# A change to a kernel

A Trainium2 kernel in raw Bass. Each change is traced through the code before it is run; then its result is given, and at the end why.

## The kernel

This version passes the check below. Parts that the changes do not touch are left out, as marked.

~~~python
from contextlib import ExitStack
import concourse.bass as bass
from concourse import mybir
from concourse.alu_op_type import AluOpType as ALU
F32 = mybir.dt.float32
F32R = mybir.dt.float32r
ACT = mybir.ActivationFunctionType
AX = mybir.AxisListType
P = 128
NB = 8
ROWS = 256
COLS = 512
BANK = 512
EPS = 1e-5
KEY_MASKED = -3.0e38
LOWEST = -3.4e38
TURN_LAG = 2
MIX_LAG = 4
SLOTS = 4
STAT_AT = (7, 9, 11, 13)
class Count:
    def __init__(self, sem, per, base=0):
        self.sem, self.per, self.base = sem, per, base
def wait(eng, count, b, k, back=0):
    value = b * count.per + (k - back * count.per + count.base)
    if not (isinstance(value, int) and value <= count.base):
        eng.wait_ge(count.sem, value)
def chain_value(b, count, done, chained):
    if "first" not in chained:
        return done
    return b * count.per + (done + chained["first"] - count.per)
def iterations(eng, run):
    run(0, True, False)
    with eng.Fori(1, NB) as b:
        run(b, False, False)
    run(NB, False, True)
def raw(ap):
    return ap.bitcast(F32)
def product(nc, out, lhs, rhs, start, stop):
    nc.tensor.matmul(out, lhs[0], rhs[0], start=start, stop=False)
    nc.tensor.matmul(out, lhs[0], rhs[1], start=False, stop=False)
    return nc.tensor.matmul(out, lhs[1], rhs[0], start=False, stop=stop)
def attention_stage(nc, name, x_in, x_out, kv_in, weights, cols, ident_dram, *, head_dim, queries,
                    keys, halves=1, norm=False, self_kv=False, kv_also_q=False, key_mask=None,
                    fixed_mask=None, score_mask=None, channel_out=False, v_row=None, out_row=None,
                    norm_out=False, res_in=None):
    cols_dram, at_col, n_cols = cols
    NG = weights["o"].shape[0] // P
    CH = NG * P
    OW = weights["o"].shape[1]
    G = P // head_dim
    H = NG * G
    NI = queries // P
    NJ = keys // P
    II = BANK // keys
    SPG = NI // II
    QW = II * P
    UPG = SPG * G
    U = UPG * NG
    S = SPG * NG
    TILES = min(G, 4)
    TW = P // TILES
    HPT = G // TILES
    VN = min(CH, BANK)
    NV = NJ * (CH // VN)
    KX = 4 if norm else 2
    KC = 0 if self_kv else kv_in.shape[1] // P
    scale = float(head_dim) ** -0.5
    from_x = [("x", k) for k in range(KX)]
    from_c = [("c", k) for k in range(KC)]
    q_from = from_x + (from_c if kv_also_q else [])
    kv_from = q_from if (self_kv or kv_also_q) else from_c
    masked = key_mask is not None or fixed_mask is not None or score_mask is not None
    BACK = UPG if UPG > 2 * MIX_LAG - 1 else 2 * UPG
    first_back = U - BACK
    aside = {}
    def put(p, *items):
        aside.setdefault(p, []).extend(items)
    if norm:
        put(-BACK, ("stats", 0))
        put(-BACK + 1, ("root", 0))
        if not self_kv:
            put(-BACK + 2, ("split", "c"))
        put(-BACK + 2, ("norm", 0))
        put(-BACK + 3, ("turnx", 0), ("turnx", 1))
        put(-BACK + 4, ("xsplit", 0), ("xsplit", 1))
        put(-BACK + 5, ("q", 0))
    else:
        q_at = -max(2 * G, 5)
        put(q_at - 3, ("split", "x"))
        put(q_at - 2, ("split", "c"))
        put(q_at, ("q", 0))
    put(-2, ("k", 0))
    for i in range(NV):
        put(MIX_LAG - 1 + i * G // NV, ("v", i))
    put(first_back - 1, ("res", 0))
    plan = []
    for p in range(-BACK, first_back):
        def at_unit(kind, x, per=1):
            total = U // per
            return (kind, x % total, 1 if x < 0 else 0)
        n = p % U
        g, r = divmod(n, UPG)
        if r == 0 and g + 1 < NG:
            plan.append(("q", g + 1, int(p < 0)))
        if p == 0:
            plan.append(("mask", 0, 0))
        plan.append(at_unit("score", p))
        if r == 0 and g + 1 < NG:
            plan.append(("k", g + 1, int(p < 0)))
        before = [item for item in aside.get(p, []) if item[0] != "v"]
        plan += [(kind, i, 0) for kind, i in before]
        plan.append(at_unit("turn", p - TURN_LAG))
        m = p - MIX_LAG
        if m % G == 0:
            plan.append(at_unit("keep", m // G - 1, G))
        if p in (MIX_LAG, MIX_LAG + max(1, G // 2)):
            plan.append(("out", int(p > MIX_LAG), 1))
        if m % G == G - 1:
            plan.append(at_unit("mix", m // G, G))
        plan += [(kind, i, 0) for kind, i in aside.get(p, []) if kind == "v"]
        if norm_out and p in STAT_AT:
            plan.append(("stat", STAT_AT.index(p), 1))
    bank_users = [x for x, (kind, i, _) in enumerate(plan)
                  if kind in ("q", "k", "v", "turnx", "out") or (kind == "stat" and i < 2)]
    assert len(bank_users) % 2 == 0
    bank_of = {x: n % 2 for n, x in enumerate(bank_users)}
    in_items = [plan[x][:2] for back in (0, 1) for x in bank_users
                if plan[x][0] not in ("out", "stat") and plan[x][2] == back]
    in_dve_items = [it for it in in_items if it[0] != "q"]
    with ExitStack() as ctx:
        def sb(what, shape, dt=F32):
            return ctx.enter_context(nc.sbuf_tensor(f"{name}_{what}", shape, dt))
        def pair(what, shape):
            return sb(what + "_high", shape, F32R), sb(what + "_low", shape, F32R)
        sems = []
        def sem(what):
            sems.append(nc.alloc_semaphore(f"{name}_{what}"))
            return sems[-1]
        def count(what, per, base=0):
            return Count(sem(what), per, base)
        ident = sb("ident", [P, P])
        col = sb("cols", [P, n_cols])
# ... lines 144 to 146 left out
        x_raw = sb("x_raw", [P, 2, COLS])
        res = sb("res", [P, 2, COLS])
        if norm:
            xn = sb("xn", [P, 2, COLS])
            xt32 = sb("xt32", [P, 4, ROWS])
            x2 = pair("x", [P, 4, ROWS])
            stats = sb("stats", [P, 2, 6])
            mean_var = sb("mean_var", [P, 2, 2])
            std = sb("std", [P, 2])
# ... lines 156 to 196 left out
            rstd_n = y_sb[:, 1, :]
        staging = ([turned[:, a, g, :] for a in range(2) for g in range(2)] + [probs[:, a, :] for a in range(2)]
                   + [y_sb[:, a, :] for a in range(2)])
        STAGING = len(staging)
        def ps(what, shape):
            return ctx.enter_context(nc.psum_tensor(f"{name}_{what}", shape, F32))
        ps_in = [ps(f"in{i}", [P, BANK]) for i in range(2)]
        SCORES = 3 if 4 * QW <= BANK else 2
        ps_score = [ps(f"score{i}", [P, BANK]) for i in range(SCORES)]
        ps_turn = [ps(f"turn{i}", [P, BANK]) for i in range(2)]
        ps_mix = [ps(f"mix{i}", [P, BANK]) for i in range(4 - SCORES)]
        mix_at = [ps_mix[i % len(ps_mix)][:, (i // len(ps_mix)) * 2 * QW:][:, 0:2 * QW]
                  .rearrange("p (a n) -> p a n", a=2) for i in range(2)]
        w_loaded = [sem(f"weights_loaded{i}") for i in range(STAGING)]
        consts_in, x_loaded, c_loaded = sem("consts_in"), sem("x_loaded"), sem("c_loaded")
        res_loaded, mask_loaded = sem("res_loaded"), sem("mask_loaded")
        stored, setup = sem("stored"), sem("setup")
        passed_dve, passed_pool, passed_sp = sem("passed_dve"), sem("passed_pool"), sem("passed_sp")
        w_high, w_low = sem("weights_high"), sem("weights_low")
        in_ready = count("projected", len(in_items))
        scored, turned_ready, mix_ready = count("scored", U), count("turned", U), count("mixed", S)
        out_ready, stat_ready = count("out_ready", 2), count("stat_ready", 2)
        in_act, in_dve = count("in_taken_act", NG), count("in_taken_dve", len(in_dve_items))
        kept_act, kept_dve = count("turned_kept_act", U // 2), count("turned_kept_dve", U // 2)
        mix_taken, out_taken, stat_taken = count("mix_taken", S), count("out_taken", 2, base=2), count("stat_taken", 2)
        exped, maxed, inv_ready = count("exped", U), count("maxed", U), count("inverted", S)
        k_high, q_padded = count("k_high", NG), count("q_padded", NG * G)
        mixed_high, mixed_low = count("mixed_high", S), count("mixed_low", S)
        NXS = 2 if norm else 1
        x_high, x_low = count("x_high", NXS), count("x_low", NXS)
        c_high, c_low = count("c_high", 1), count("c_low", 1)
        mv_ready, std_ready, xn_ready = count("mean_var", 1), count("std", 1), count("x_normed", 1)
        res_ready, mask_ready = count("res_ready", 1), count("mask_ready", 1)
        sq_ready, std_n_ready, normed_out = count("squares", 1), count("std_n", 1), count("normed_out", 1)
        dve_chain = count("dve_chain", (2 if norm else 0) + 2 * S + (1 if norm_out else 0)
                          + (0 if not masked else U if key_mask is not None else 2 * U))
        pool_chain = count("pool_chain", 2 * NG + (1 if key_mask is not None else 0))
        n_setup = 2 + (1 if norm_out else 0) + (1 if HPT > 1 else 0) + (1 if fixed_mask is not None else 0)
        n_consts = 3 + (v_row is not None) + (out_row is not None) + (fixed_mask is not None)
        y_done, y_signals = (normed_out, 1) if norm_out else (out_taken, 2)
        x_src = x_in.rearrange("b (k p) l -> b p k l", p=P)
        r_src = (x_in if res_in is None else res_in).rearrange("b (k p) l -> b p k l", p=P)
        y_dst = x_out.rearrange("b (k p) l -> b p k l", p=P)
        if not self_kv:
            c_src = kv_in.rearrange("b (k p) l -> b p k l", p=P)
        pieces = []
        for which, n_from in (("q", len(q_from)), ("k", len(kv_from)), ("v", len(kv_from))):
            for h in range(halves):
                for i in range(n_from):
                    pieces.append((which, h * n_from + i, weights[which][h][i]))
        for g in range(NG):
            pieces.append(("o", g, weights["o"][g * P:(g + 1) * P, :]))
        def pieces_through(which):
            return max(n for n, (kind, _, _) in enumerate(pieces) if kind == which) + 1
        def freed(i, slots):
            before = i - slots if i >= slots else max(u for u in range(U) if u % slots == i % slots) - U
            return before + 1
        def steps(first, last):
            for x, (kind, i, back) in enumerate(plan):
                if not (first and back) and not (last and not back):
                    yield x, kind, i, back
        with nc.Block() as block:
            @block.sync
            def _(sp):
# ... lines 261 to 272 left out
                def mask_load(b):
                    if key_mask is not None:
                        sp.dma_start(mask_next[:, :], key_mask[b].partition_broadcast(P)).then_inc(mask_loaded, 16)
                    elif score_mask is not None:
                        sp.dma_start(mask_next[:, :, :], score_mask(b)).then_inc(mask_loaded, 16)
                for n, (which, block_i, src) in enumerate(pieces):
                    if n == pieces_through("k"):
                        mask_load(0)
                        sp.dma_start(res[:, :, :], r_src[0]).then_inc(res_loaded, 16)
                    if n >= STAGING:
                        sp.wait_ge(w_low, n - STAGING + 1)
                    sp.dma_start(staging[n % STAGING][:, 0:src.shape[1]], src).then_inc(w_loaded[n % STAGING], 16)
                sp.sem_inc(stored, 16)
                with sp.Fori(1, NB) as b:
                    if norm:
                        wait(sp, xn_ready, b, 0)
                    else:
# ... lines 290 to 294 left out
                    if key_mask is not None or score_mask is not None:
                        wait(sp, mask_ready, b, 0)
                        sp.sem_inc(passed_sp, 1)
                        mask_load(b)
                    wait(sp, y_done, b, y_signals, back=1)
                    sp.dma_start(y_dst[b - 1], y_sb[:, :, :]).then_inc(stored, 16)
                    sp.dma_start(res[:, :, :], r_src[b]).then_inc(res_loaded, 16)
                wait(sp, y_done, NB, y_signals, back=1)
                sp.dma_start(y_dst[NB - 1], y_sb[:, :, :]).then_inc(stored, 16)
                sp.wait_ge(stored, 16 * NB + 16)
            @block.gpsimd
            def _(pool):
# ... lines 307 to 309 left out
                if HPT > 1:
                    nc.gpsimd.memset(v_sb[:, :, :], 0.0).then_inc(setup, 1)
                pool.wait_ge(consts_in, 16 * n_consts)
                nc.gpsimd.tensor_scalar(q_bias[:, :], col[:, at_col["q"]:at_col["q"] + NG], scale, 1.0,
                                        ALU.mult, ALU.mult).then_inc(setup, 1)
# ... lines 315 to 318 left out
                def run(b, first, last):
                    done = [0]
                    def linked(ins):
                        done[0] += 1
                        ins.then_inc(pool_chain.sem, 1)
                        pool.wait_ge(pool_chain.sem, chain_value(b, pool_chain, done[0], chained))
                        pool.sem_inc(passed_pool, 1)
                    for _, kind, i, back in steps(first, last):
                        if kind == "q":
                            wait(pool, in_act, b, i + 1, back)
                            wait(pool, scored, b, (i - 1) * UPG, back)
                            pool.sem_inc(passed_pool, 1)
                            flat = q_flat[:, :]
                            linked(nc.gpsimd.tensor_scalar(q_part[:, :], flat, 1.0, 1.0, ALU.mult, ALU.mult))
                            linked(nc.gpsimd.tensor_tensor(q_part[:, :], flat, raw(q_part[:, :]), ALU.subtract))
                            for h in range(G):
                                nc.gpsimd.tensor_scalar(q2[0][:, i % 2, h, :], flat, head_mask[:, h:h + 1], 1.0,
                                                        ALU.mult, ALU.mult)
                                ins = nc.gpsimd.tensor_scalar(q2[1][:, i % 2, h, :], raw(q_part[:, :]),
                                                              head_mask[:, h:h + 1], 1.0, ALU.mult, ALU.mult)
                                ins.then_inc(q_padded.sem, 1)
                        elif kind == "mask" and (key_mask is not None or score_mask is not None):
                            pool.wait_ge(mask_loaded, 16 * b + 16)
                            wait(pool, maxed, b, 0)
                            pool.sem_inc(passed_pool, 1)
                            if key_mask is not None:
                                linked(nc.gpsimd.tensor_copy(mask_add[:, 0, :], mask_next[:, :]))
                                nc.gpsimd.tensor_scalar(mask_add[:, 0, :], mask_add[:, 0, :], -KEY_MASKED,
                                                        KEY_MASKED, ALU.mult, ALU.add).then_inc(mask_ready.sem, 1)
                            else:
                                nc.gpsimd.tensor_scalar(mask_mul[:, :, :], mask_next[:, :, :], 1.0, 1.0,
                                                        ALU.mult, ALU.mult)
                                nc.gpsimd.tensor_scalar(mask_add[:, :, :], mask_next[:, :, :], 10000.0, -10000.0,
                                                        ALU.mult, ALU.add).then_inc(mask_ready.sem, 1)
                        elif kind == "res" and out_row is not None:
                            pool.wait_ge(res_loaded, 16 * b + 16)
                            pool.sem_inc(passed_pool, 1)
                            for t in range(2):
                                ins = nc.gpsimd.tensor_tensor(res[:, t, :], res[:, t, :], o_bias[:, :], ALU.add)
                            ins.then_inc(res_ready.sem, 1)
                    if first:
                        chained["first"] = done[0]
                iterations(pool, run)
            @block.scalar
            def _(act):
                split_until = [0]
                def split_weights(which):
                    for n in range(split_until[0], pieces_through(which)):
                        kind, i, src = pieces[n]
                        act.wait_ge(w_loaded[n % STAGING], 16 * (n // STAGING + 1))
                        nc.scalar.activation(w[kind][0][:, i, :], staging[n % STAGING][:, 0:src.shape[1]], ACT.Copy
                                             ).then_inc(w_high, 1)
                        split_until[0] = n + 1
                act.wait_ge(consts_in, 16 * n_consts)
                act.wait_ge(setup, n_setup)
                def run(b, first, last):
                    for x, kind, i, back in steps(first, last):
                        if first and kind in ("q", "k", "score"):
                            split_weights("o" if kind == "score" else kind)
                        if kind == "split":
                            src, dst, loaded, high = ((x_raw, x2, x_loaded, x_high) if i == "x"
                                                      else (c_raw, c2, c_loaded, c_high))
                            act.wait_ge(loaded, 16 * b + 16)
                            wait(act, in_ready, b, 0)
                            nc.scalar.activation(dst[0][:, :, :], src[:, :, :], ACT.Copy).then_inc(high.sem, 1)
                        elif kind == "root":
                            wait(act, mv_ready, b, 1)
                            nc.scalar.activation(std[:, :], mean_var[:, :, 1], ACT.Sqrt, bias=eps_col[:, 0:1]
                                                 ).then_inc(std_ready.sem, 1)
                        elif kind == "xsplit":
                            wait(act, in_dve, b, in_dve_items.index(("turnx", i)) + 1)
                            wait(act, in_ready, b, 0)
                            nc.scalar.activation(x2[0][:, 2 * i:2 * i + 2, :], xt32[:, 2 * i:2 * i + 2, :], ACT.Copy
# ... lines 392 to 397 left out
                        elif kind == "k":
                            wait(act, in_ready, b, in_items.index((kind, i)) + 1, back)
                            wait(act, scored, b, (i - 1) * UPG, back)
                            c = at_col["k"] + i
                            nc.scalar.activation(k2[0][:, i % 2, :], ps_in[bank_of[x]][:, 0:keys], ACT.Identity,
                                                 bias=col[:, c:c + 1]).then_inc(k_high.sem, 1)
                        elif kind == "score":
# ... lines 405 to 413 left out
                            ins.then_inc(exped.sem, 1)
                        elif kind == "turn" and i % 2 == 0:
                            wait(act, turned_ready, b, i + 1, back)
                            nc.scalar.activation(turned[:, (i // G) % 2, i % G, :], ps_turn[i % 2][:, :], ACT.Copy
                                                 ).then_inc(kept_act.sem, 1)
                        elif kind == "keep":
                            g, st = divmod(i, SPG)
                            wait(act, mix_taken, b, i + 1, back)
                            nc.scalar.activation(mixed2[0][:, g, st * QW:(st + 1) * QW], mixed32[:, i % 2, :],
                                                 ACT.Copy).then_inc(mixed_high.sem, 1)
                        elif kind == "stat" and i == 0:
                            act.wait_ge(stored, b * 16)
                            wait(act, stat_taken, b, 1, back)
                            nc.scalar.activation(sq[:, :, :], res[:, :, :], ACT.Square).then_inc(sq_ready.sem, 1)
                        elif kind == "stat" and i == 2:
                            wait(act, stat_taken, b, 2, back)
                            nc.scalar.activation(rstd_n, rstd_n, ACT.Sqrt).then_inc(std_n_ready.sem, 1)
                iterations(act, run)
            @block.vector
            def _(dve):
                split_until = [0]
                def split_weights(which):
                    for n in range(split_until[0], pieces_through(which)):
                        kind, i, src = pieces[n]
                        dve.wait_ge(w_high, n + 1)
                        nc.vector.tensor_tensor(w[kind][1][:, i, :], staging[n % STAGING][:, 0:src.shape[1]],
                                                raw(w[kind][0][:, i, :]), ALU.subtract).then_inc(w_low, 1)
                        split_until[0] = n + 1
                dve.sem_inc(out_taken.sem, out_taken.base)
                dve.wait_ge(consts_in, 16 * n_consts)
                dve.wait_ge(setup, n_setup)
                chained = {}
                def run(b, first, last):
                    done = [0]
                    def linked(ins, apart=False):
                        done[0] += 1
                        ins.then_inc(dve_chain.sem, 1)
                        dve.wait_ge(dve_chain.sem, chain_value(b, dve_chain, done[0], chained))
                        if apart:
                            dve.sem_inc(passed_dve, 1)
                    for x, kind, i, back in steps(first, last):
                        if first and kind in ("q", "k", "score"):
                            split_weights("o" if kind == "score" else kind)
                        if kind == "split":
                            src, dst, high, low = ((x_raw, x2, x_high, x_low) if i == "x"
                                                   else (c_raw, c2, c_high, c_low))
                            wait(dve, high, b, 1)
                            nc.vector.tensor_tensor(dst[1][:, :, :], src[:, :, :], raw(dst[0][:, :, :]), ALU.subtract
                                                    ).then_inc(low.sem, 1)
                        elif kind == "stats":
                            dve.wait_ge(x_loaded, 16 * b + 16)
                            for t in range(2):
                                ins = nc.vector.bn_stats(stats[:, t, :], x_raw[:, t, :])
                            linked(ins, apart=True)
                            for t in range(2):
                                ins = nc.vector.bn_aggr(mean_var[:, t, :], stats[:, t, :])
                            ins.then_inc(mv_ready.sem, 1)
                        elif kind == "norm":
                            wait(dve, std_ready, b, 1)
                            linked(nc.vector.reciprocal(rstd[:, :], std[:, :]))
# ... lines 474 to 476 left out
                            ins.then_inc(xn_ready.sem, 1)
                        elif kind == "turnx":
                            wait(dve, in_ready, b, in_items.index((kind, i)) + 1)
                            for k in (2 * i, 2 * i + 1):
# ... lines 481 to 484 left out
                            ins.then_inc(in_dve.sem, 1)
                        elif kind == "xsplit":
                            wait(dve, x_high, b, i + 1)
                            nc.vector.tensor_tensor(x2[1][:, 2 * i:2 * i + 2, :], xt32[:, 2 * i:2 * i + 2, :],
# ... lines 489 to 513 left out
                        elif kind == "score":
                            if i == 0 and (key_mask is not None or score_mask is not None):
                                wait(dve, mask_ready, b, 1)
                            wait(dve, scored, b, i + 1, back)
                            wait(dve, exped, b, freed(i, SLOTS), back)
                            if key_mask is not None:
                                dve.sem_inc(passed_dve, 1)
                            s = ps_score[i % SCORES][:, :].rearrange("p (t k) -> p t k", t=II)
                            if not masked:
                                nc.vector.tensor_reduce(neg_max[:, i % SLOTS, :], s, AX.X, ALU.max, negate=True
                                                        ).then_inc(maxed.sem, 1)
                            else:
# ... lines 526 to 528 left out
                                for t in range(II):
                                    ins = nc.vector.tensor_tensor_reduce(
                                        sm[:, t, :], s[:, t, :] if key_mask is not None else sm[:, t, :],
                                        mask_add[:, 0 if key_mask is not None else t, :],
                                        1.0, LOWEST, ALU.add, ALU.max, row_max[:, i % SLOTS, t:t + 1])
                                linked(ins)
                                nc.vector.tensor_scalar(neg_max[:, i % SLOTS, :], row_max[:, i % SLOTS, :], -1.0, None,
# ... lines 536 to 548 left out
                        elif kind == "mix":
                            wait(dve, mix_ready, b, i + 1, back)
                            wait(dve, mix_taken, b, i, back)
                            linked(nc.vector.tensor_copy(inv_cols[:, :], mix_at[i % 2][:, 1, :]))
                            wait(dve, mixed_low, b, i - 1, back)
                            nc.vector.tensor_tensor(mixed32[:, i % 2, :], mix_at[i % 2][:, 0, :],
                                                    inv_cols[:, :], ALU.mult).then_inc(mix_taken.sem, 1)
                        elif kind == "keep":
                            g, st = divmod(i, SPG)
                            at = slice(st * QW, (st + 1) * QW)
                            wait(dve, mixed_high, b, i + 1, back)
                            nc.vector.tensor_tensor(mixed2[1][:, g, at], mixed32[:, i % 2, :],
                                                    raw(mixed2[0][:, g, at]), ALU.subtract).then_inc(mixed_low.sem, 1)
                        elif kind == "out":
                            wait(dve, out_ready, b, i + 1, back)
                            ps_out = ps_in[bank_of[x]][:, :]
                            if i == 0:
                                if out_row is not None:
                                    wait(dve, res_ready, b, 1, back)
                                else:
                                    dve.wait_ge(res_loaded, b * 16)
                                dve.wait_ge(stored, b * 16)
                            dst = res if norm_out else y_sb
                            if "o" in at_col:
                                c = at_col["o"] + i
                                ins = nc.vector.scalar_tensor_tensor(dst[:, i, :], ps_out, col[:, c:c + 1],
                                                                     res[:, i, :], ALU.add, ALU.add)
                            else:
                                ins = nc.vector.tensor_tensor(dst[:, i, :], ps_out, res[:, i, :], ALU.add)
                            ins.then_inc(out_taken.sem, 1)
                        elif kind == "stat" and i == 0:
                            wait(dve, stat_ready, b, 1, back)
                            for t in range(2):
                                ins = nc.vector.tensor_tensor(res[:, t, :], res[:, t, :], ps_in[bank_of[x]][:, :],
                                                              ALU.subtract)
                            ins.then_inc(stat_taken.sem, 1)
                        elif kind == "stat" and i == 1:
                            wait(dve, stat_ready, b, 2, back)
                            nc.vector.tensor_scalar(rstd_n, ps_in[bank_of[x]][:, :], 1.0, EPS, ALU.mult, ALU.add
                                                    ).then_inc(stat_taken.sem, 1)
                        elif kind == "stat" and i == 3:
                            wait(dve, std_n_ready, b, 1, back)
                            linked(nc.vector.reciprocal(rstd_n, rstd_n))
                            for t in range(2):
                                ins = nc.vector.tensor_tensor(y_sb[:, t, :], res[:, t, :], rstd_n, ALU.mult)
                            ins.then_inc(normed_out.sem, 1)
                    if first:
                        chained["first"] = done[0]
                iterations(dve, run)
            @block.tensor
            def _(pe):
                pe.wait_ge(consts_in, 16 * n_consts)
                pe.wait_ge(setup, n_setup)
                def bank_free(x, b, first, last):
                    n = bank_users.index(x) - 2
                    while n >= 0 and (first if plan[bank_users[n]][2] else last):
                        n -= 2
                    kind, i, back = plan[bank_users[n]]
                    assert n >= 0 or not back or kind == "out"
                    back += 1 if n < 0 else 0
                    if kind in ("stat", "out"):
                        wait(pe, stat_taken if kind == "stat" else out_taken, b, i + 1, back)
                    elif kind == "q":
                        wait(pe, in_act, b, i + 1, back)
                    else:
                        wait(pe, in_dve, b, in_dve_items.index((kind, i)) + 1, back)
                def operand(src, part, at):
                    kind, k = src
                    return (x2 if kind == "x" else c2)[part][:, k, at]
                def run(b, first, last):
                    seen = set()
                    def have(kinds):
                        for kind, _ in kinds:
                            if kind not in seen:
                                seen.add(kind)
                                wait(pe, x_low if kind == "x" else c_low, b, NXS if kind == "x" else 1)
                    def weights_split(which):
                        if first and which not in seen:
                            seen.add(which)
                            pe.wait_ge(w_low, pieces_through(which))
                    for x, kind, i, back in steps(first, last):
                        if x in bank_of:
                            bank_free(x, b, first, last)
                            bank = ps_in[bank_of[x]]
                        if kind == "turnx":
                            wait(pe, xn_ready, b, 1)
                            for k in (2 * i, 2 * i + 1):
# ... lines 636 to 665 left out
                        elif kind == "score":
                            g, r = divmod(i, UPG)
                            st, h = divmod(r, G)
                            if st == 0:
# ... lines 670 to 689 left out
                        elif kind == "mix":
                            g, st = divmod(i, SPG)
                            wait(pe, inv_ready, b, i + 1, back)
                            wait(pe, mix_taken, b, i + 1 - len(ps_mix), back)
                            wait(pe, kept_act, b, (i + 1) * G // 2, back)
                            wait(pe, kept_dve, b, (i + 1) * G // 2, back)
                            if i == 0:
                                wait(pe, in_dve, b, in_dve_items.index(("v", NV - 1)) + 1, back)
                            bank = mix_at[i % 2]
                            for t in range(II):
# ... lines 700 to 710 left out
                        elif kind == "out":
                            if i == 0:
                                wait(pe, mixed_low, b, S, back)
                                pe.wait_ge(w_low, len(pieces))
                            for g in range(NG):
# ... lines 716 to 721 left out
                            ins.then_inc(out_ready.sem, 1)
                        elif kind == "stat" and i < 2:
                            if i == 0:
                                wait(pe, out_taken, b, 2, back)
                            else:
                                wait(pe, sq_ready, b, 1, back)
                            src = res if i == 0 else sq
                            for t in range(2):
                                ins = nc.tensor.matmul(bank[:, :], ones[:, :], src[:, t, :], start=(t == 0), stop=(t == 1))
# ... lines 731 to 734 left out
def mlp_stage(nc, name, x_in, x_out, w_up, w_down, out_row, cols, ident_dram):
    cols_dram, at_col, n_cols = cols
    KD = COLS // P
    HC = w_up.shape[1] // P
    UPS = HC * ROWS // BANK
    UP_BANKS = 4
    EACH = HC // UPS
    plan = [("stats", 0, 0), ("root", 0, 0), ("norm", 0, 0), ("out", 0, 1), ("turnx", 0, 0), ("turnx", 1, 0),
            ("xsplit", 0, 0), ("xsplit", 1, 0), ("out", 1, 1), ("res", 0, 0)]
    plan += [("up", c, 0) for c in range(UPS)]
    pieces = [("up", k, c * BANK, w_up[k * P:(k + 1) * P, c * BANK:(c + 1) * BANK])
              for c in range(HC * P // BANK) for k in range(KD)]
    N_UP = len(pieces)
    pieces += [("down", m, 0, w_down[m * P:(m + 1) * P, :]) for m in range(HC)]
    with ExitStack() as ctx:
        def sb(what, shape, dt=F32):
            return ctx.enter_context(nc.sbuf_tensor(f"{name}_{what}", shape, dt))
        def pair(what, shape):
            return sb(what + "_high", shape, F32R), sb(what + "_low", shape, F32R)
        sems = []
        def sem(what):
            sems.append(nc.alloc_semaphore(f"{name}_{what}"))
            return sems[-1]
        def count(what, per, base=0):
            return Count(sem(what), per, base)
        ident = sb("ident", [P, P])
        up2 = pair("w_up", [P, KD, HC * P])
# ... lines 762 to 764 left out
        x_raw = sb("x_raw", [P, 2, COLS])
        res = sb("res", [P, 2, COLS])
        xn = sb("xn", [P, 2, COLS])
        xt32 = sb("xt32", [P, KD, ROWS])
# ... lines 769 to 772 left out
        staged = sb("staged", [P, 2, BANK])
        stats = sb("stats", [P, 2, 6])
        mean_var = sb("mean_var", [P, 2, 2])
        std = sb("std", [P, 2])
# ... lines 777 to 780 left out
        def place(n):
            if n < N_UP:
                return n % 6, n // 6, n - 6 + 1
            m = n - N_UP
            had = len([u for u in range(N_UP) if u % 6 == m % 4])
            return m % 4, had + m // 4, N_UP if m < 4 else n - 4 + 1
        def ps(what):
            return ctx.enter_context(nc.psum_tensor(f"{name}_{what}", [P, BANK], F32))
# ... lines 789 to 794 left out
        passed_dve, passed_pool = sem("passed_dve"), sem("passed_pool")
        turned_ready, up_ready, out_ready = count("turned", 2), count("up_ready", UPS), count("out_ready", 2)
        mv_ready, std_ready, xn_ready = count("mean_var", 1), count("std", 1), count("x_normed", 1)
        turned_taken, x_high, x_low = count("turned_taken", 2), count("x_high", 2), count("x_low", 2)
        h_high, h_low = count("hidden_high", UPS), count("hidden_low", UPS)
        out_taken, res_ready = count("out_taken", 2, base=2), count("res_ready", 1)
        dve_chain = count("dve_chain", 2)
        x_src = x_in.rearrange("b (k p) l -> b p k l", p=P)
        y_dst = x_out.rearrange("b (k p) l -> b p k l", p=P)
        def steps(first, last):
            for kind, i, back in plan:
                if not (first and back) and not (last and not back):
                    yield kind, i, back
        def down_pieces(c):
            return range(N_UP + c * EACH, N_UP + (c + 1) * EACH)
        with nc.Block() as block:
            @block.sync
            def _(sp):
# ... lines 813 to 822 left out
                with sp.Fori(1, NB) as b:
                    wait(sp, xn_ready, b, 0)
                    wait(sp, res_ready, b, 0)
                    sp.dma_start(x_raw[:, :, :], x_src[b]).then_inc(x_loaded, 16)
                    wait(sp, out_taken, b, 2, back=1)
                    sp.dma_start(y_dst[b - 1], y_sb[:, :, :]).then_inc(stored, 16)
                wait(sp, out_taken, NB, 2, back=1)
                sp.dma_start(y_dst[NB - 1], y_sb[:, :, :]).then_inc(stored, 16)
                sp.wait_ge(stored, 16 * NB + 16)
            @block.gpsimd
            def _(pool):
                nc.gpsimd.memset(eps_col[:, :], EPS).then_inc(setup, 1)
                pool.wait_ge(consts_in, 16 * 3)
                def run(b, first, last):
                    for kind, i, back in steps(first, last):
                        if kind == "res":
                            pool.wait_ge(x_loaded, 16 * b + 16)
                            wait(pool, out_taken, b, 0)
                            pool.sem_inc(passed_pool, 1)
                            for t in range(2):
                                ins = nc.gpsimd.tensor_tensor(res[:, t, :], x_raw[:, t, :], o_bias[:, :], ALU.add)
                            ins.then_inc(res_ready.sem, 1)
                iterations(pool, run)
            @block.scalar
            def _(act):
                def split(n):
                    which, i, c, src = pieces[n]
                    at, had, _ = place(n)
                    act.wait_ge(w_loaded[at], 16 * (had + 1))
                    w = up2 if which == "up" else down2
                    nc.scalar.activation(w[0][:, i, c:c + BANK], places[place(n)[0]], ACT.Copy).then_inc(w_high, 1)
# ... lines 854 to 887 left out
            def _(dve):
                def split(n):
                    which, i, c, src = pieces[n]
                    w = up2 if which == "up" else down2
                    dve.wait_ge(w_high, n + 1)
                    nc.vector.tensor_tensor(w[1][:, i, c:c + BANK], places[place(n)[0]], raw(w[0][:, i, c:c + BANK]), ALU.subtract
                                            ).then_inc(w_low, 1)
                dve.sem_inc(out_taken.sem, out_taken.base)
                dve.wait_ge(consts_in, 16 * 3)
                def run(b, first, last):
                    for kind, i, back in steps(first, last):
# ... lines 899 to 941 left out
                        elif kind == "out":
# ... lines 943 to 946 left out
                            nc.vector.tensor_tensor(y_sb[:, i, :], ps_out[i][:, :], res[:, i, :], ALU.add
                                                    ).then_inc(out_taken.sem, 1)
                iterations(dve, run)
            @block.tensor
            def _(pe):
                pe.wait_ge(consts_in, 16 * 3)
                def run(b, first, last):
                    for kind, i, back in steps(first, last):
# ... lines 955 to 975 left out
                        elif kind == "out":
                            if i == 0:
                                pe.wait_ge(w_low, len(pieces))
                            wait(pe, out_taken, b, i + 1 - 2, back)
                            for m in range(HC):
                                if i == 0 and m % EACH == 0:
# ... lines 982 to 988 left out
def program(nc, t, out):
    step = [nc.dram_tensor(f"step{i}", (NB, ROWS, COLS), F32).ap() for i in range(7)]
    ctx_c, ctx_t = t["ctx"], t["ctx_t"]
    def rows(name, first, n, c0, c1):
        return [t[name][first + i * P:first + (i + 1) * P, c0:c1] for i in range(n)]
    def cols(name, **at):
        return t[name], at, t[name].shape[1]
# ... lines 996 to 1036 left out
    def a(name):
        return np.asarray(i[name])
    def col(*vectors):
        return np.ascontiguousarray(np.concatenate([v.reshape(-1, P).T for v in vectors], axis=1))
    def turned(m):
        return np.ascontiguousarray(m.T)
    def head_mask(d):
        return np.ascontiguousarray(np.kron(np.eye(P // d, dtype=np.float32), np.ones((d, 1), np.float32)))
# ... lines 1045 to 1072 left out
def kernel(**inputs):
    import concourse.bacc as bacc
    import numpy as np
    from concourse.bass_utils import run_bass_kernel_spmd
    nc = bacc.Bacc("TRN2", target_bir_lowering=False, num_devices=1)
    arrays = {f"in_{k}": np.ascontiguousarray(v) for k, v in layout(inputs).items()}
    t = {k[3:]: nc.dram_tensor(k, v.shape, mybir.dt.from_np(v.dtype), kind="ExternalInput").ap()
         for k, v in arrays.items()}
    out = nc.dram_tensor("out", (NB, ROWS, COLS), F32, kind="ExternalOutput").ap()
    program(nc, t, out)
    r = run_bass_kernel_spmd(nc, [arrays], core_ids=[0])
    return r.results[0]["out"]
~~~

## The check

Each version is built for the chip and then run in the instruction-level simulator with its race detector on. The run must end, and the outputs must be finite and agree with the reference within bounds. A version can fail by a data race, a semaphore race, a deadlock, NaN or inf, wrong values, a read of memory that it has not written, or a refusal by the build. The simulator fills memory that was never written with NaN and refuses most reads of bytes that still belong to an earlier tile.

## Change 1, to the kernel above

~~~diff
--- before.py
+++ after.py
@@ -71,29 +71,30 @@
     q_from = from_x + (from_c if kv_also_q else [])
     kv_from = q_from if (self_kv or kv_also_q) else from_c
     masked = key_mask is not None or fixed_mask is not None or score_mask is not None
-    BACK = UPG if UPG > 2 * MIX_LAG - 1 else 2 * UPG
+    BACK = 3 * UPG if norm else UPG
+    mix_lag = MIX_LAG - 1 if norm else MIX_LAG
     first_back = U - BACK
     aside = {}
     def put(p, *items):
         aside.setdefault(p, []).extend(items)
     if norm:
-        put(-BACK, ("stats", 0))
-        put(-BACK + 1, ("root", 0))
+        put(-12, ("stats", 0))
+        put(-11, ("root", 0))
+        put(-10, ("norm", 0))
+        put(-9, ("turnx", 0), ("turnx", 1))
+        put(-7, ("xsplit", 0), ("xsplit", 1))
         if not self_kv:
-            put(-BACK + 2, ("split", "c"))
-        put(-BACK + 2, ("norm", 0))
-        put(-BACK + 3, ("turnx", 0), ("turnx", 1))
-        put(-BACK + 4, ("xsplit", 0), ("xsplit", 1))
-        put(-BACK + 5, ("q", 0))
+            put(-6, ("split", "c"))
+        put(-5, ("q", 0))
+        put(-3, ("k", 0))
     else:
         q_at = -max(2 * G, 5)
         put(q_at - 3, ("split", "x"))
         put(q_at - 2, ("split", "c"))
         put(q_at, ("q", 0))
-    put(-2, ("k", 0))
+        put(-2, ("k", 0))
     for i in range(NV):
-        put(MIX_LAG - 1 + i * G // NV, ("v", i))
-    put(first_back - 1, ("res", 0))
+        put(min(mix_lag - 1 + i * G // NV, first_back - 1), ("v", i))
     plan = []
     for p in range(-BACK, first_back):
         def at_unit(kind, x, per=1):
@@ -101,21 +102,25 @@
             return (kind, x % total, 1 if x < 0 else 0)
         n = p % U
         g, r = divmod(n, UPG)
+        if p == 0:
+            plan.append(("mask", 0, 0))
+        if p == -6:
+            plan.append(("res", 0, 1))
         if r == 0 and g + 1 < NG:
             plan.append(("q", g + 1, int(p < 0)))
-        if p == 0:
-            plan.append(("mask", 0, 0))
         plan.append(at_unit("score", p))
         if r == 0 and g + 1 < NG:
             plan.append(("k", g + 1, int(p < 0)))
         before = [item for item in aside.get(p, []) if item[0] != "v"]
         plan += [(kind, i, 0) for kind, i in before]
         plan.append(at_unit("turn", p - TURN_LAG))
-        m = p - MIX_LAG
+        m = p - mix_lag
         if m % G == 0:
             plan.append(at_unit("keep", m // G - 1, G))
-        if p in (MIX_LAG, MIX_LAG + max(1, G // 2)):
-            plan.append(("out", int(p > MIX_LAG), 1))
+        if p == mix_lag:
+            plan.append(("out", 0, 1))
+        if p == min(mix_lag + 1, first_back - 1):
+            plan.append(("out", 1, 1))
         if m % G == G - 1:
             plan.append(at_unit("mix", m // G, G))
         plan += [(kind, i, 0) for kind, i in aside.get(p, []) if kind == "v"]
@@ -351,7 +356,7 @@
                                 nc.gpsimd.tensor_scalar(mask_add[:, :, :], mask_next[:, :, :], 10000.0, -10000.0,
                                                         ALU.mult, ALU.add).then_inc(mask_ready.sem, 1)
                         elif kind == "res" and out_row is not None:
-                            pool.wait_ge(res_loaded, 16 * b + 16)
+                            pool.wait_ge(res_loaded, b * 16)
                             pool.sem_inc(passed_pool, 1)
                             for t in range(2):
                                 ins = nc.gpsimd.tensor_tensor(res[:, t, :], res[:, t, :], o_bias[:, :], ALU.add)
~~~

### Trace

1. The diff, hunk by hunk.
   - `BACK` becomes `3 * UPG` for norm stages and `UPG` otherwise. `mix_lag` is 3 for norm stages.
   - The norm items get fixed positions: stats -12, root -11, norm -10, turnx -9, xsplit -7, split c -6, q0 -5, k0 -3. They touch `x2`, `xt32` and both `ps_in` banks.
   - The v positions are clamped to `first_back - 1`.
   - `res` moves to p == -6 with back 1, and `q` now follows `mask`.
   - turn, keep, mix and out use `mix_lag`. `out` 1 sits at `min(mix_lag + 1, first_back - 1)`.
   - Pool's `res` wait becomes `res_loaded >= b * 16`.

2. Sizes. `layout` and `program` are partly left out, so head_dim and keys of the norm stages are not printed. Limits follow from the code. The passing version puts q0 at `-BACK + 5`, ahead of score 0, so BACK was at least 8. That means UPG is 4 (BACK 8) or at least 8. The new numbers fit UPG = 4: stats at -12 is exactly `-3 * UPG`. With NG = 4 (CH 512), U = 16 and `first_back` = 4. That makes `p == mix_lag` = 3 the last position and makes `min(mix_lag + 1, first_back - 1)` bite. The trace uses UPG 4, with 8 as the alternative.

3. Does the `res` move read the right data? Run b now handles batch b-1. SP loads res[0], giving 16, and loads res[b] in trip b after `wait(sp, y_done, b, y_signals, back=1)`. So `res_loaded` = 16*b means res[b-1] has landed, and res[b] cannot start before the outputs of b-1 are done. `out` waits `res_ready` with back 1, value b, which is the b-th increment. Run 0 skips the item and run 8 executes it, so the total is 8. This closes.

4. Are the q2/k2 slots free? At UPG 4, p = -12 is unit 4. The order of groups is q2,k2 (p=-12), q3,k3 (p=-8), q0 (-5), k0 (-3), q1,k1 (0). q0 waits `scored >= b*16 - 4`, twelve scores of batch b-1. Score p=-5 is unit 11, the twelfth, and it is ahead in the plan. q1 waits b*16, reached at p=-1. This closes.

5. Is `x2` overwritten too soon? q3 and k3 of batch b-1 are projected at p=-8 and xsplit comes at -7, behind `wait(act, in_ready, b, 0)`. By position that is late enough, but the wait depends on how `in_ready` counts.

6. How does `in_ready` count? The unchanged line builds `in_items` as `for back in (0, 1) for x in bank_users`: turnx0, turnx1, q0, k0, q1, k1, the v items, then q2, k2, q3, k3. A wait value is an item's place in that list. This is true only if a batch's back items all execute before the next batch's first item. Previously, with BACK 8, q3 and k3 stood at -8 and turnx at -5, so the order held. Now the execution order in run b is q2(b-1), k2(b-1), turnx0(b), turnx1(b), q3(b-1), k3(b-1). The order is broken.

7. Run 1, with N = len(in_items) and D = len(in_dve_items). Run 0 executed only back-0 items, so `in_ready` starts at N-4 and `in_dve` at D-2 (k2 and k3 missing). PE projects q2 and k2: `in_ready` N-2. DVE takes k2: `in_dve` D-1. PE does turnx0 (N-1).
   - Banks alternate: q2 0, k2 1, turnx0 0, turnx1 1, q3 0, k3 1.
   - `bank_free` for turnx1 looks at k2, value D + (D-1-D) = D-1, which is met. `in_ready` becomes N.

8. What does DVE need for turnx0? `wait(dve, in_ready, b, in_items.index((kind, i)) + 1)` with b=1 gives N + 1. The count is N, and the next increment is q3's on PE.
   What does PE need for q3? `bank_free` steps back two users to turnx0, which is not skipped in a middle run. It waits `in_dve`, index 0, so D + 1. The count is D-1, and only DVE, stopped before turnx0, can raise it. PE waits for DVE and DVE for PE, both in program order.

9. Can another engine break the cycle? ACT at q3 (back 1) waits N + (N-1) - N = N-1, already met by turnx0, so it takes bank 0 holding the turned x instead of q3. At k3 it would wait N, also met. These are false releases, but ACT increments `in_act` and `k_high`, neither `in_ready` nor `in_dve`. Pool increments neither. The cycle stands. ACT's reads follow turnx0 and turnx1 on the semaphore, and PE is held before rewriting bank 0, so the early reads need not surface first as a race.

10. Do the builder's asserts fire earlier? With keys 256 and G 4, NV = 2 puts v0 at p=2 and v1 at 3. Bank users are q2 k2 t0 t1 q3 k3 q0 k0 q1 k1 v0 out0 out1 v1, fourteen, even. In run 0, turnx0 steps past q2 to out1, which the assert allows. The build goes on.

11. The alternative UPG 8: BACK 24 puts q3 and k3 at -16, before turnx at -9, so the counts agree and the cycle is absent. Channel stages keep BACK = UPG whenever UPG is at least 8, and their q and k items keep their order.

12. Weighing. The constants -12, lag 3 and the clamp to `first_back - 1` point to UPG 4. There the cycle between `in_ready` and `in_dve` is met in the first trip after run 0 of a norm stage, on every schedule. The false release of ACT is second. The forecast is a deadlock, and the remaining doubt is the unprinted shape.

Verdict before the run: it deadlocks (chance of passing: 9 in 100).

### Result

The version failed with a data race.

~~~text
PsumBankConflict: PSUM bank conflict (core 0): PE WRITE(l1_in0) and the earlier DVE READ(l1_in0) both use PSUM bank 0, partitions 0-31, and nothing orders them: the earlier instruction is DVE instruction #1256 and engine PE is only synchronized with DVE instructions through #1250.
Prior Instruction I-5193 : DVE TensorTensor wait:S[l1_projected]>=7 out=[dt.float32@l1_v_set:[[1024, 128], [1, 512]]] in=[dt.float32@l1_in0_set:[[512, 128], [1, 512]], dt.float32@l1_v_bias_set:[[512, 128], [1, 512]]] op=AluOpType.add  update:S[l1_in_taken_dve]++1
Current Instruction I-5864 :  PE Matmult wait:S[l1_out_taken]>=R[PE_tmp_5861] out=[dt.float32@l1_in0_set:[[512, 128], [1, 256]]] in=[dt.float32r@l1_x_high_set:[[1024, 128], [1, 256]], dt.float32r@l1_wq_high_set+256:[[2048, 128], [1, 128]]] start_tensor_calc=True stop_tensor_calc=False tile_size=(128, 128) tile_position=(0, 0) 
~~~

## Trying a fix

The message: in `l1`, PE writes `l1_in0` for q2 (`l1_wq_high_set+256`) while DVE's read of v0 (seventh projected item, hence `>=7`) is unordered. The clamp and the new `out` positions end the bank users as v0, out0, out1, v1. For q2, `bank_free` therefore picks out1 two batches back: `2*b + (2 - 4 + 2)`, which is 2 in trip 1, the base already supplied. Run 0 skipped out1, so v0 was bank 0's last user. Earlier, v1 held that place. The repair must also wait for the last user that run 0 executed; inside `bank_free` this serves every stage's order. Separately, step 8 found a cycle not yet reached: turnx at -9 precedes q3 and k3 at -8, against `in_items`. Turnx at -8 follows them.

~~~diff
--- before.py
+++ after.py
@@ -82,5 +82,5 @@
         put(-11, ("root", 0))
         put(-10, ("norm", 0))
-        put(-9, ("turnx", 0), ("turnx", 1))
+        put(-8, ("turnx", 0), ("turnx", 1))
         put(-7, ("xsplit", 0), ("xsplit", 1))
         if not self_kv:
@@ -611,11 +611,16 @@
                     kind, i, back = plan[bank_users[n]]
                     assert n >= 0 or not back or kind == "out"
-                    back += 1 if n < 0 else 0
-                    if kind in ("stat", "out"):
-                        wait(pe, stat_taken if kind == "stat" else out_taken, b, i + 1, back)
-                    elif kind == "q":
-                        wait(pe, in_act, b, i + 1, back)
-                    else:
-                        wait(pe, in_dve, b, in_dve_items.index((kind, i)) + 1, back)
+                    prior = [(kind, i, back + (1 if n < 0 else 0))]
+                    if n < 0 and back:
+                        while plan[bank_users[n]][2]:
+                            n -= 2
+                        prior.append(plan[bank_users[n]][:2] + (1,))
+                    for kind, i, back in prior:
+                        if kind in ("stat", "out"):
+                            wait(pe, stat_taken if kind == "stat" else out_taken, b, i + 1, back)
+                        elif kind == "q":
+                            wait(pe, in_act, b, i + 1, back)
+                        else:
+                            wait(pe, in_dve, b, in_dve_items.index((kind, i)) + 1, back)
                 def operand(src, part, at):
                     kind, k = src
~~~

In trip 1, q2 now waits for `in_dve` 5, the increment of v0, so bank 0 is released. In later trips the out1 wait stays beside it. With turnx behind k3, the projection counts agree with execution order, and xsplit at -7 still follows every read of `x2`. Run 0 asks for no positive count. The remaining risk is a buffer or wait in left-out lines that the longer `BACK` or shorter lag breaks, hidden until now by the early stop. Chance of passing: 72 in 100.

The patched version stopped with an error in the simulator.

~~~text
ValueError: sem-ge-reg wait on semaphore #130 (l1_mix_taken) compares with register PE_tmp_5962 = -1, which the hardware reads as unsigned 4294967295. A wait value must be between 0 and 2147483647.
~~~

### A second try, on top of the first

The run shows the bank conflict gone; a fault it hid now shows. In `l1` every queue runs trip 1 with `b` in a register. With `BACK` at `3 * UPG`, mix 0 moves to p=-10 and carries back 1; before, it stood at p=7 with back 0. `QW` is 256, so `SCORES` is 2, `len(ps_mix)` is 2 and S is 4: `wait(pe, mix_taken, ...)` asks for 1*4 + (0 + 1 - 2 - 4) = -1. DVE's `mixed_low` wait in mix 0 gives 4 + (0 - 1 - 4) = -1 as well. `wait` drops such values only when `b` is a Python integer. One repair is to give trip 1 that integer, since from `b` 2 both waits are real. Peeling it in `iterations` covers both, and likely similar waits in left-out lines; deleting them would lose buffer protection.

~~~diff
--- before.py
+++ after.py
@@ -32,5 +32,6 @@
 def iterations(eng, run):
     run(0, True, False)
-    with eng.Fori(1, NB) as b:
+    run(1, False, False)
+    with eng.Fori(2, NB) as b:
         run(b, False, False)
     run(NB, False, True)
~~~

Trip 1 now reaches `wait` with an integer, so -1 is dropped, and batch 0 indeed has no earlier mix. In trip 2 both waits evaluate to 3, and every item still runs once per batch. `chain_value` gives the same totals for an integer. SP keeps its own loop. The new cost is a second printed copy of the body; the remaining risk is a stale buffer under the shorter lag, or an unprinted line that the longer `BACK` upsets. Chance of passing: 72 in 100.

The patched version passed the check.

The run confirms that q2's missing order and the -1 waits are cured; no chip ran it. Turnx at -8 was not tested alone. The change's plan stays, except that turnx gives up one unit of lead. Peeling also lengthens the emitted program of every other stage. "Run 0 asks for no positive count" holds only for the added wait: q0 waits for `in_dve` 1. The mention of left-out waits was a guess.

## Why change 1 failed

A wait protects a bank by itself only if it counts the increment of the last user that really ran, or a later increment ordered after it; otherwise some other wait must order that user. The loop `while n >= 0 and ...` in `bank_free` skips unexecuted users only while n is not negative, so across the wrap-around it trusted the plan's order. In the passing kernel the first bank user of trip 1 is q3. Its predecessor at -2 is v1, which run 0 executes, so q3 got a real wait. K3 in bank 1 names out1, which run 0 skips, yet that version passed, so other waits must order its bank. For q2 in the changed plan the message shows that none does.

The second fault follows from `wait`: it drops a value that needs no waiting only when it is a Python integer. A value computed from a loop register must be non-negative from the first trip on. Mix 0 met this before the change because run 0 executed it.

A chip is exposed too. The Trainium skill's PSUM page says a TensorE write and a VectorE read in one bank and quadrant at once raise `PSUM_COLLISION`. Without overlap, an early write could still replace v0. Whether the timing meets this is not run.

The trace in hindsight. Step 7 went wrong. It ran "PE projects q2 and k2" without evaluating `bank_free` for q2, and assumed the bank was free. It then checked `bank_free` only for turnx1, and step 8 for q3. Step 10 had the full order, with out1 at -2 and v0 at -4, and saw that `bank_free` could land on out1. It tested only the assert there, not what the wait guards.

The cycle of steps 6 to 8 recounts correctly with N=12 and D=8: DVE's turnx0 needs 13 against 12, and PE's q3 needs 9 against 7. No run reached it, and trip 1 of the unpatched plan could not: mix 0 stands at p=-10, ahead of turnx at -9, and there the wait for -1 stops PE, while DVE waits for PE's `mix_ready`. So step 7 was also wrong to let PE do turnx0, and step 12 to say that the cycle is met on every schedule. The cycle would be a real further fault only once the waits for -1 are cured. The patched version lacks it, since turnx now follows q3 and k3.

Step 1 also misread the diff in a small way: `turn` still uses `TURN_LAG`, and only keep, mix, out and the v positions use `mix_lag`. No step noticed that mix 0 now first runs in trip 1, where its waits go below zero. The second run showed that for `mix_taken` on PE. DVE's `mixed_low` wait has the same arithmetic, though no message named it.

To carry over. When a software-pipelined plan is reordered, recompute for the first loop trip each PSUM bank's wait at the wrap-around, and check that its named predecessor really ran in the peeled run rather than the wait being met by a semaphore's base. Where it did not run, find another wait that orders the last user that did, or add one. Check too that no wait value computed from the loop register is negative in that trip. Do this before following later count mismatches.
